# A change to a kernel

A Trainium2 kernel in raw Bass. Each change is traced through the code before it is run; then its result is given, and at the end why.

## The inputs

From the reference program:

~~~python
kernel_name = 'mk_prb_d1_jaxref_r2_8697a6'
~~~

The reference program's inputs, by name, type and shape:

~~~text
L0_attn_x: float32 [4, 1024, 1024]
L0_attn_Wq: float32 [1024, 1024]
L0_attn_bq: float32 [1024]
L0_attn_Wk: float32 [1024, 1024]
L0_attn_bk: float32 [1024]
L0_attn_Wv: float32 [1024, 1024]
L0_attn_bv: float32 [1024]
L0_attn_Wg: float32 [1024, 1024]
L0_attn_bg: float32 [1024]
L0_attn_Wo: float32 [1024, 1024]
L0_attn_bo: float32 [1024]
L0_attn_gn_w: float32 [1024]
L0_attn_gn_b: float32 [1024]
L0_attn_decay: float32 [16]
L0_ffn_weight: float32 [1024, 1024]
L0_ffn_bias: float32 [1024]
L0_ffn_x_tensor_scale: float32 []
~~~

## The kernel

This version passes the check below. Parts that the changes do not touch are left out, as marked.

~~~python
from contextlib import ExitStack
import numpy as np
import concourse.bass as bass
from concourse import mybir
F32 = mybir.dt.float32
F16 = mybir.dt.float16
BF16 = mybir.dt.bfloat16
I32 = mybir.dt.int32
ALU = mybir.AluOpType
ACT = mybir.ActivationFunctionType
AX_X = mybir.AxisListType.X
RMAX = bass.bass_isa.ReduceOp.max
ds = bass.ds
P = 128
BATCH, SEQ, E = 4, 1024, 1024
HEADS = 16
HD = E // HEADS
PAIRS = HEADS // 2
KT = E // P
HK = KT // 2
GROUP = 512
# ... lines 22 to 27 stand in the diff
EXP_BITS = 0x7F800000
F8_MAX, F4_MAX = 448.0, 6.0
RSQRT_SEED = 0x5F3759DF
ROOT_BIAS = float(127 << 22)
MATS = ("k", "v", "q", "g")
PREP = (("k", 0), ("v", 1), ("q", 0), ("g", 1))
START, FIRST_A, FIRST_B, SECOND, MIDDLE, TAIL = range(6)
FIRST = (FIRST_A, FIRST_B)
BODIES = (0, CH // 2, CH // 2, CH, CH * (GROUPS - 2), CH)
PER = {
    "mm0_full": (1, 4, 4, 5, 5, 1), "mm0_free": (1, 4, 4, 5, 5, 1),
    "mm1_full": (1, 4, 4, 5, 6, 1), "mm1_free": (1, 4, 4, 5, 6, 1),
    "t0_full": (4, 5, 5, 5, 5, 1), "t0_free": (5, 5, 5, 5, 5, 1),
    "t1_full": (4, 3, 3, 3, 4, 1), "t1_free": (5, 3, 3, 3, 4, 1),
    "scores_full": (0, 2, 2, 2, 2, 0), "probs_ready": (1, 2, 2, 2, 2, 0),
    "kq_split": (0, 4, 4, 4, 4, 0), "qdec_ready": (0, 2, 2, 2, 2, 0),
    "attn_full": (1, 2, 2, 2, 2, 0), "gstats": (0, 2, 2, 2, 2, 0), "normed": (1, 2, 2, 2, 2, 0),
    "gated": (1, 2, 2, 2, 2, 0), "y_ready": (1, 2, 2, 2, 2, 0),
    "xn_ready": (4, 1, 1, 1, 1, 0), "xq_ready": (1, 1, 1, 1, 1, 0),
    "xhi_ready": (8, 1, 1, 1, 1, 0), "xlo_ready": (1, 1, 1, 1, 1, 0), "xnT_ready": (4, 0, 0, 0, 0, 0),
    "f_max": (1, 2, 2, 0, 0, 0),
    "res_biased": (0, 0, 0, 1, 1, 1), "out_ready": (0, 0, 0, 1, 1, 1), "late_full": (0, 0, 0, 0, 0, 2), "late_added": (0, 0, 0, 0, 0, 2), "late_ready": (1, 0, 0, 0, 0, 1),
    "xqf_ready": (0, 0, 0, 2, 0, 0), "xqf_moved": (1, 0, 0, 2, 0, 0), "f_loaded": (0, 2, 2, 2, 0, 0),
    "o_hi": (0, 0, 2, 0, 0, 0), "o_lo": (0, 0, 2, 0, 0, 0),
    "xq_moved": (1, 1, 1, 1, 1, 0), "x_moved": (1, 2, 2, 2, 2, 0),
# ... lines 53 to 59 stand in the diff
PRIMED_ACT = ("mm0_free", "mm1_free", "t0_free", "t1_free", "normed")
PRIMED_DVE = ("probs_ready", "xq_ready", "f_max", "late_ready")
PRIMED_POOL = ("gated", "y_ready", "xlo_ready")
PRIMED_SP = ("out_stored", "late_stored", "xq_moved", "xqf_moved", "x_moved")
PRIMED = PRIMED_PE + PRIMED_ACT + PRIMED_DVE + PRIMED_POOL + PRIMED_SP
def at(name, phase, body, k):
    unit = 16 if name in DMA else 1
    if phase == START:
# ... lines 68 to 70 left out
def bank_uses(phase):
    t0 = ("k0", "u0", "v1", "u1", "g1")
    t1 = ("v0", "k1", "g0")
    return {n: (0, i + 1) for i, n in enumerate(t0)} | {n: (1, i + 1) for i, n in enumerate(t1)}
def mm_use(phase, u, n):
    if phase in FIRST and n % 2:
        return u + 1 if n == 1 else u + 3
    return 2 * u + 1 + n // 2
def ring_slot(phase, u, n):
    if phase in FIRST and n == 3:
        return (3, 0) if u == 0 else (1, 2)
    return n, u
def run_phase(eng, phase, body):
    if phase == MIDDLE:
        for g in range(GROUPS - 2):
            with eng.Fori(0, CH) as q:
                body(MIDDLE, q + g * CH, g % 2, q, g + 2)
    else:
        group = {FIRST_A: 0, FIRST_B: 0, SECOND: 1, TAIL: GROUPS}[phase]
        with eng.Fori(0, BODIES[phase]) as i:
            body(phase, i, group % 2, i + CH // 2 if phase == FIRST_B else i, group)
def build(nc, a):
    with ExitStack() as ctx:
        def sb(name, shape, dt=F32):
            return ctx.enter_context(nc.sbuf_tensor(name, shape, dt))
        def bank(name):
            return ctx.enter_context(nc.psum_tensor(name, [P, GROUP], F32))
        xnT = sb("xnT", [P, 2, 2, KT, GROUP], F16)
        yT = sb("yT", [P, 2, 2, PAIRS, GROUP], F16)
        wo = sb("wo", [P, 2, KT, E], F16)
        wf = sb("wf", [P, KT, E], BF16)
# ... lines 102 to 108 stand in the diff
        bias = sb("bias", [P, 4, PAIRS])
        gnp = sb("gnp", [P, 2, PAIRS])
        out_bias = sb("out_bias", [P, E])
        dec_h = sb("dec_h", [P, HEADS])
        dec_c = sb("dec_c", [P, PAIRS])
        cols = sb("cols", [P, 26])
        maxs = sb("maxs", [P, 34])
        alls = sb("alls", [P, 34])
        carry = sb("carry", [P, PAIRS, VW])
        kT = sb("kT", [P, GROUP])
        kparts = sb("kparts", [P, 2, GROUP], F16)
        qparts = sb("qparts", [P, 2, GROUP], F16)
        vT = sb("vT", [P, GROUP])
        qT = sb("qT", [P, GROUP])
        gate = sb("gate", [P, 2, GROUP])
# ... lines 124 to 130 stand in the diff
        gst = sb("gst", [P, 2 * CH, 6])
        xt = sb("xt", [P, E])
        xa = sb("xa", [P, GROUP])
        xm = sb("xm", [P, GROUP])
        xq = sb("xq", [P, E], BF16)
        xhl = sb("xhl", [P, 2, E], F16)
        ftile = sb("ftile", [P, E])
        xqf = sb("xqf", [P, E], BF16)
# ... lines 139 to 141 left out
        UP, DOWN, EXTRA, FMAX = 0, 6, 20, 25
# ... lines 143 to 145 left out
        x_ts, x_r6, w_ts, w_r6, ffn_scale, out_scale, bound, left, tmp = (col(12 + i) for i in range(9))
        kq_up, kq_down = {"k": col(21), "q": col(22)}, {"k": col(23), "q": col(24)}
        y_up, y_down = col(UP + 5), col(DOWN + 5)
        mm = [bank("mm0"), bank("mm1")]
        tp = [bank("tp0"), bank("tp1")]
        banks = {"mm0": mm[0], "mm1": mm[1], "t0": tp[0], "t1": tp[1]}
        four = ctx.enter_context(nc.psum_tensor("four", [P, 4, GROUP], F32))
        sc = [four[:, 0], four[:, 1]]
        ao = [four[:, 2], four[:, 3]]
        s = {name: ctx.enter_context(nc.semaphore(name)) for name in PER}
        const_in = ctx.enter_context(nc.semaphore("const_in"))
        staged = [ctx.enter_context(nc.semaphore(f"staged{j}")) for j in range(2)]
        bounded = ctx.enter_context(nc.semaphore("bounded"))
        bounded_too = ctx.enter_context(nc.semaphore("bounded_too"))
        row_max = ctx.enter_context(nc.semaphore("row_max"))
        all_max = ctx.enter_context(nc.semaphore("all_max"))
        scales = ctx.enter_context(nc.semaphore("scales"))
        s["scale_step"] = ctx.enter_context(nc.semaphore("scale_step"))
        hi_done = ctx.enter_context(nc.semaphore("hi_done"))
        lo_done = ctx.enter_context(nc.semaphore("lo_done"))
        stored = [ctx.enter_context(nc.semaphore(f"stored{j}")) for j in range(2)]
# ... lines 167 to 172 stand in the diff
        piece = [xqT[:].rearrange("p a b c d -> p (a b c d)").bitcast(F16)
                 .rearrange("p (r h x) -> p r h x", r=PAIRS, h=2),
                 xnT[:, 1].rearrange("p a b c -> p (a b c)").rearrange("p (r h x) -> p r h x", r=PAIRS, h=2)]
        half_of = lambda i, h: stage[PREP[i][1]][:, h * HK * E:(h + 1) * HK * E]
        NCONST = 12
        o_raw = [wf[:].rearrange("p a b -> p (a b)").bitcast(F32),
                 yT[:, 1].rearrange("p a b c -> p (a b c)").bitcast(F32)]
        QUARTER = KT * E // 4
# ... lines 181 to 186 stand in the diff
        @block.sync
        def _(sp):
            for name in PRIMED_SP:
                sp.sem_inc(s[name], 16)
            def load_stage(i):
                sp.dma_start(stage[PREP[i][1]], a["w_" + PREP[i][0]]).then_inc(staged[PREP[i][1]], 16)
            def store_parts(i):
                for h in range(2):
                    sp.wait_ge(hi_done, 2 * i + h + 1)
                    sp.wait_ge(lo_done, 2 * i + h + 1)
                    sp.dma_start(wring[:, i, :, h * HK:(h + 1) * HK, :].rearrange("p b k x -> p b (k x)"),
                                 piece[h][:, 0]).then_inc(s["w_" + MATS[i]], 16)
                    for r in range(PAIRS + 1):
                        dst = a["parts"][i, r].rearrange("p (b y x) -> p b y x", b=2, y=2)[:, :, h, :]
                        sp.dma_start(dst, piece[h][:, r % PAIRS]).then_inc(stored[h], 16)
# ... lines 202 to 208 stand in the diff
            load_stage(0)
            load_stage(1)
            def body(phase, i, parity, q, group):
                w = waiter(sp, phase, i)
                rows = ds(group * GROUP - GROUP + q * P, P) if phase not in FIRST else None
                f_rows = [a["w_f"][ds(q * (2 * P) + j * P, P), :] for j in range(2)]
                def load_x(ahead):
                    first = group * GROUP + GROUP + q * P + ahead * P
                    sp.dma_start(xt[:], a["x"][ds(first, P), :]).then_inc(s["x_loaded"], 16)
                def load_f(j):
                    sp.dma_start(ftile[:], f_rows[j]).then_inc(s["f_loaded"], 16)
                def move_x_parts():
                    w("xlo_ready", 1)
                    for j in range(2):
                        sp.dma_start(xnT[:, 1 - parity, j, :, ds(q * P, P)], xhl[:, j, :], transpose=True)\
                          .then_inc(s["x_moved"], 16)
                def move_x():
                    sp.dma_start(xqT[:, 1 - parity, ds(q, 1)].rearrange("p a k t -> p (a k) t"), xq[:],
                                 transpose=True).then_inc(s["xq_moved"], 16)
                def move_f(j):
                    w("xqf_ready", j + 1)
                    sp.dma_start(wf[:, :, ds(q * (2 * P) + j * P, P)], xqf[:], transpose=True)\
                      .then_inc(s["xqf_moved"], 16)
                def load_slice(u, n, into=None):
# ... lines 233 to 239 left out
                    sp.dma_start(wring[:, slot].rearrange("p a b c -> p (a b c)"),
                                 a["parts"][n, ds(q * 2 + nxt, 1)].rearrange("a p n -> p (a n)"))\
                      .then_inc(s["w_" + MATS[slot]], 16)
                if phase == TAIL:
                    w("attn_full", 0)
                    w("res_biased", 0)
                    sp.dma_start(late_res, a["x"][rows, :]).then_inc(s["res_loaded"], 16)
                    w("late_stored", 0)
                    sp.wait_ge(s["x_loaded"], at("x_loaded", TAIL, 0, 0))
                    sp.dma_start(xt[:], a["out"][ds(q * P, P), :]).then_inc(s["x_loaded"], 16)
                    w("late_ready", 1)
                    sp.dma_start(a["out"][ds(q * P, P), :], xt[:]).then_inc(s["late_stored"], 16)
                    w("out_ready", 1)
                    sp.dma_start(a["out"][rows, :], res[:]).then_inc(s["out_stored"], 16)
                    return
                if phase in FIRST:
# ... lines 256 to 270 left out
                    if phase == FIRST_A:
                        for h in range(2):
                            sp.dma_start(o_raw[h][:, ds(i * QUARTER, QUARTER)],
                                         a["w_o"][:, ds(i * QUARTER + h * 2 * QUARTER, QUARTER)])\
# ... lines 275 to 287 left out
                sp.dma_start(res[:], a["x"][rows, :]).then_inc(s["res_loaded"], 16)
                if phase == SECOND:
# ... lines 290 to 306 left out
                    sp.dma_start(a["out"][rows, :], res[:]).then_inc(s["out_stored"], 16)
# ... lines 308 to 317 left out
                sp.dma_start(a["out"][rows, :], res[:]).then_inc(s["out_stored"], 16)
# ... lines 319 to 325 left out
            for phase in (FIRST_B, SECOND, MIDDLE, TAIL):
# ... lines 327 to 331 left out
        def _(pool):
            for name in PRIMED_POOL:
                pool.sem_inc(s[name], 1)
# ... lines 335 to 348 left out
            def body(phase, i, parity, q, group):
# ... lines 350 to 354 left out
                def decay_q(u):
                    w("kq_split", 2 * u + 2)
                    factor = qfac[:, ds(q * 2 + u, 1), :].broadcast_to([P, CH, P])
                    nc.gpsimd.tensor_tensor(qT[:].rearrange("p (c t) -> p c t", c=CH),
                                            qT[:].rearrange("p (c t) -> p c t", c=CH), factor,
                                            ALU.mult).then_inc(s["qdec_ready"], 1)
                def gate_y(u):
# ... lines 362 to 364 left out
                    hi, lo = (yT[:, parity, j, ds(q * 2 + u, 1), :].rearrange("p a t -> p (a t)") for j in range(2))
# ... lines 366 to 381 left out
                split(1, kT, kparts)
                split(2, qT, qparts)
                decay_q(0)
                x_lo()
                split(3, kT, kparts)
                if phase == MIDDLE:
                    add_biases()
                split(4, qT, qparts)
                decay_q(1)
                gate_y(0)
                if phase == SECOND:
# ... lines 393 to 397 left out
            pool.wait_ge(s["f_max"], at("f_max", SECOND, 0, 0))
            nc.gpsimd.partition_all_reduce(alls[:, FMAX:FMAX + KT], maxs[:, FMAX:FMAX + KT],
                                           P, RMAX).then_inc(all_max, 1)
            for phase in (SECOND, MIDDLE, TAIL):
                run_phase(pool, phase, body)
        @block.scalar
        def _(act):
            for name in PRIMED_ACT:
# ... lines 406 to 416 stand in the diff
                                     tp[bank][:].rearrange("p (k t) -> p k t", k=HK),
                                     ACT.Copy).then_inc(s["xhi_ready"], 1)
            def bound_weight(i):
                j = PREP[i][1]
                act.wait_ge(staged[j], 16 * sum(n == j for _, n in PREP[:i + 1]))
                for c in range(2):
                    if i or c:
# ... lines 424 to 427 left out
            def split_hi(i):
                act.wait_ge(scales, i + 1)
                for h in range(2):
# ... lines 431 to 435 left out
                    nc.scalar.activation(dst, src, ACT.Copy, scale=col(UP + i)).then_inc(hi_done, 1)
# ... lines 437 to 444 left out
            def square_o(w, q):
# ... lines 446 to 448 left out
                for h in range(2):
                    nc.scalar.activation(squares[:, ds(q * QUARTER + h * (2 * QUARTER), QUARTER)],
                                         o_raw[h][:, ds(q * QUARTER, QUARTER)], ACT.Square,
                                         accum_out=maxs[:, ds(q * 2 + (4 * 4 + h), 1)]).then_inc(bounded, 1)
            def split_o_hi(i, h):
                if h == 0:
                    act.wait_ge(scales, 5)
                nc.scalar.activation(wo[:, 0, ds(i * 2 + h * HK, 2), :].rearrange("p a b -> p (a b)"),
                                     o_raw[h][:, ds(i * QUARTER, QUARTER)], ACT.Copy,
                                     scale=col(UP + 4)).then_inc(s["o_hi"], 1)
            def body(phase, i, parity, q, group):
                w = waiter(act, phase, i)
                uses = bank_uses(phase)
                def pair(u):
                    return ds(q * 2 + u, 1)
                def evacuate(u, n):
                    use = mm_use(phase, u, n)
                    w(f"mm{n % 2}_full", use)
                    dst = (kT[:], vT[:], qT[:], gate[:, u])[n]
# ... lines 468 to 471 left out
                    if n % 2 == 0:
                        nc.scalar.activation((kparts, None, qparts)[n][:, 0], mm[0][:], ACT.Identity,
                                             bias=bias[:, n, pair(u)], scale=down[MATS[n]])
                    nc.scalar.activation(dst, mm[n % 2][:], ACT.Silu if n == 3 else ACT.Identity,
                                         bias=bias[:, n, pair(u)], scale=down[MATS[n]])\
# ... lines 477 to 481 left out
                def decay_k(u):
                    bk, use = uses[f"k{u}"]
                    w(f"t{bk}_full", use)
                    for h in range(2):
                        last = nc.scalar.activation(
                            kn[:, :, h, :], tp[bk][:].rearrange("p (c h d) -> p c h d", c=CH, h=2)[:, :, h, :],
                            ACT.Copy, scale=kfac[:, ds(q * 4 + 2 * u + h, 1)])
                    last.then_inc(s[f"t{bk}_free"], 1)
                def copy_v(u):
                    bk, use = uses[f"v{u}"]
                    w(f"t{bk}_full", use)
                    nc.scalar.activation(v1[:, :, :, 0:HD], tp[bk][:].rearrange("p (c h d) -> p c h d", c=CH, h=2),
                                         ACT.Copy).then_inc(s[f"t{bk}_free"], 1)
                def normalize(u):
                    w("gstats", u + 1)
                    for c in range(CH):
                        for h in range(2):
                            g = h * CH + c
                            last = nc.scalar.activation(
                                work[:, c * P + h * HD:c * P + (h + 1) * HD], ao[h][:, c * VW:c * VW + HD],
                                ACT.Identity, bias=gs[:, 1, g:g + 1], scale=gs[:, 4, g:g + 1])
                    last.then_inc(s["normed"], 1)
                def affine(u):
# ... lines 505 to 507 left out
                    nc.scalar.activation(gn[:], tp[bk][:],
                                         ACT.Identity, bias=gnp[:, 1, pair(u)], scale=gnp[:, 0, pair(u)])\
# ... lines 510 to 516 left out
                if phase not in FIRST:
# ... lines 518 to 528 left out
                if phase in FIRST:
# ... lines 530 to 539 left out
            for phase in (FIRST_A, FIRST_B, SECOND, MIDDLE):
                run_phase(act, phase, body)
        @block.vector
        def _(dve):
            for name in PRIMED_DVE:
                dve.sem_inc(s[name], 1)
            here = {"phase": START, "body": 0, "n": 0}
            def then(ins):
                here["n"] += 1
                if here["phase"] is None:
                    ins.then_inc(s["scale_step"], 1)
                    dve.wait_ge(s["scale_step"], here["n"])
                else:
                    ins.then_inc(s["step"], 1)
                    dve.wait_ge(s["step"], at("step", here["phase"], here["body"], here["n"]))
# ... lines 555 to 557 left out
            def rsqrt(y, v, t):
                then(V.tensor_scalar(t.bitcast(I32), v.bitcast(I32), 1, None, ALU.logical_shift_right))
                then(V.tensor_scalar(y.bitcast(I32), t.bitcast(I32), -1.0, float(RSQRT_SEED), ALU.mult, ALU.add))
# ... lines 561 to 564 left out
            def layernorm(x):
                for h in range(2):
                    last = V.bn_stats(ls[:, 6 * h:6 * h + 6], x[:, h * GROUP:(h + 1) * GROUP])
                then(last)
# ... lines 569 to 586 left out
            def half(tile, h):
                return tile[:, h * GROUP:(h + 1) * GROUP]
            def quantize_half(tile, h, out=xq, done="xq_ready"):
                blocks = lambda z: z.rearrange("p (n b) -> p n b", b=BLK)
                b, r = (qs[:, j, h * NB:(h + 1) * NB].unsqueeze(2).broadcast_to([P, NB, BLK]) for j in (3, 4))
                then(V.tensor_tensor(blocks(xa[:]), blocks(half(tile, h)), r, ALU.mult))
                then(V.tensor_scalar(xa[:], xa[:], F4_MAX, -F4_MAX, ALU.min, ALU.max))
                then(V.tensor_scalar(xm[:].bitcast(I32), xa[:].bitcast(I32), EXP_BITS, None, ALU.bitwise_and))
                then(V.tensor_scalar(xm[:], xm[:], 1.0, 1.5 * 2.0 ** 22, ALU.max, ALU.mult))
                then(V.tensor_tensor(xa[:], xa[:], xm[:], ALU.add))
                then(V.tensor_tensor(xa[:], xa[:], xm[:], ALU.subtract))
                last = V.tensor_tensor(blocks(half(out, h)), blocks(xa[:]), b, ALU.mult)
                if h:
                    last.then_inc(s[done], 1)
                else:
                    then(last)
            def x_lo(w, parity, q, bk, use, k0, which):
                w("xhi_ready", which)
                last = V.tensor_tensor(xnT[:, parity, 1, k0:k0 + HK, ds(q * P, P)],
                                       tp[bk][:].rearrange("p (k t) -> p k t", k=HK),
                                       xnT[:, parity, 0, k0:k0 + HK, ds(q * P, P)], ALU.subtract)
                last.then_inc(s[f"t{bk}_free"], 1)
            def x_lo_last(w, parity, q, bk, which, done):
                w("xhi_ready", which)
                V.tensor_tensor(xnT[:, parity, 1, HK:KT, ds(q * P, P)],
                                tp[bk][:].rearrange("p (k t) -> p k t", k=HK),
                                xnT[:, parity, 0, HK:KT, ds(q * P, P)], ALU.subtract).then_inc(s["xnT_ready"], 1)
# ... lines 614 to 630 left out
            def prepare(i):
# ... lines 632 to 635 left out
                if m == "q":
                    then(V.tensor_scalar(down["q"], down["q"], HD ** -0.5, None, ALU.mult))
                if m in "kq":
                    largest_root(i)
                    then(V.tensor_scalar(tmp, tmp, float(E) * (1 if m == "k" else HD ** -0.5),
                                         extra_max(3 + "kq".index(m)), ALU.mult, ALU.add))
                    power_scales(kq_up[m], kq_down[m])
# ... lines 643 to 648 left out
            def split_o_lo(i, h, w):
                w("o_hi", h + 1)
                hi, lo = (wo[:, j, ds(i * 2 + h * HK, 2), :].rearrange("p a b -> p (a b)") for j in range(2))
                V.scalar_tensor_tensor(lo, o_raw[h][:, ds(i * QUARTER, QUARTER)], col(UP + 4), hi,
# ... lines 653 to 663 left out
            for t in range(CH):
                dve.wait_ge(x_in[t], 16)
                for h in range(2):
                    last = V.bn_stats(stats[:, 12 * t + 6 * h:12 * t + 6 * h + 6], xs[t][:, h * GROUP:(h + 1) * GROUP])
            then(last)
            V.memset(ls[:, 19:20], 0.0)
            for t in range(CH):
                last = V.bn_aggr(mv[:, t, :], stats[:, 12 * t:12 * t + 12])
            then(last)
# ... lines 673 to 678 left out
            V.memset(state[:], 0.0)
            then(V.memset(v1[:], 1.0))
            then(V.tensor_scalar(x_r6, x_ts, F4_MAX, None, ALU.mult))
            then(V.reciprocal(x_r6, x_r6))
            then(V.tensor_scalar(bias[:, 2, :], bias[:, 2, :], HD ** -0.5, None, ALU.mult))
            for j, src in enumerate((gnp[:, 0, :], gnp[:, 1, :], bias[:, 3, :], bias[:, 0, :], bias[:, 2, :])):
                last = V.tensor_reduce(maxs[:, EXTRA + j:EXTRA + j + 1], src, AX_X, ALU.max,
                                       apply_absolute_value=True)
            last.then_inc(row_max, 1)
# ... lines 688 to 691 left out
            prepare(1)
            w = waiter(dve, START, 0)
            for t in range(CH):
                x_lo(w, 0, t, 1, t + 1, 0, 2 * t + 1)
                x_lo_last(w, 0, t, 0, 2 * t + 2, t + 1)
            split_lo(1)
            dve.wait_ge(tables, 1)
            dve.wait_ge(bias_sum, 1)
# ... lines 700 to 709 stand in the diff
            largest_root(3)
            then(V.tensor_scalar(bound, extra_max(0), HD ** 0.5, extra_max(1), ALU.mult, ALU.add))
            then(V.tensor_scalar(tmp, tmp, float(E), extra_max(2), ALU.mult, ALU.add))
            then(V.tensor_scalar(tmp, tmp, 1.0, None, ALU.add))
            then(V.tensor_tensor(tmp, bound, tmp, ALU.mult))
            power_scales(y_up, y_down)
            then(V.tensor_scalar(gnp[:], gnp[:], y_up, None, ALU.mult))
            assert here["n"] == PER["step"][START], ("start", here["n"])
# ... lines 718 to 724 left out
            def body(phase, i, parity, q, group):
# ... lines 726 to 728 left out
                if phase == TAIL:
                    w("x_loaded", 1)
                    w("late_full", 2)
                    for h in range(2):
                        V.scalar_tensor_tensor(half(xt, h), sc[h], ffn_scale, half(xt, h), ALU.mult, ALU.add)\
# ... lines 734 to 736 left out
                    emit_half(w, 0, "mm0", 1)
                    emit_linear(w, 0, "mm1", 1)
                    emit_half(w, 1, "t0", 1)
                    emit_linear(w, 1, "t1", 1, "t0", 1)
                    emit_done(w, "t1_free", 1)
                    assert here["n"] == PER["step"][phase], (phase, here["n"])
                    return
                def mask_scores(u):
# ... lines 745 to 752 stand in the diff
                    bk, use = uses[f"u{u}"]
                    w(f"t{bk}_full", use)
# ... lines 755 to 767 stand in the diff
                    w("normed", u)
                    d, m, m2, clip, y, t, v = (gs[:, j, :] for j in range(7))
                    part = lambda j: gst[:, :, j:j + 1].rearrange("p g x -> p (g x)")
                    for h in range(2):
                        for c in range(CH):
                            g = h * CH + c
                            last = V.bn_stats(gst[:, g, :], ao[h][:, c * VW:c * VW + HD])
                    then(last)
                    sums = four[:, 2:4, 0:CH * VW].rearrange("p h (c x) -> p h c x", c=CH)[:, :, :, HD]
# ... lines 777 to 783 left out
                    then(V.scalar_tensor_tensor(v, m2, 1.0 / HD, d, ALU.mult, ALU.add))
                    then(V.tensor_tensor(v, v, clip, ALU.add))
                    rsqrt(y, v, t)
                    V.scalar_tensor_tensor(m, m, -0.5, y, ALU.mult, ALU.mult).then_inc(s["gstats"], 1)
                def find_f_max(j):
                    w("f_loaded", j + 1)
                    V.tensor_reduce(maxs[:, ds(q * 2 + (FMAX + j), 1)], ftile[:], AX_X, ALU.max,
                                    apply_absolute_value=True).then_inc(s["f_max"], 1)
                def f_half(h):
                    quantize_half(ftile, h, xqf, "xqf_ready")
                def f_scales(j):
                    w("f_loaded", j + 1)
                    quantize_scales(ftile, w_ts, w_r6)
                    w("xqf_moved", j)
                w("x_loaded", 0)
                layernorm(xt[:])
                w("xn_ready", 1)
                quantize_scales(xt, x_ts, x_r6)
                w("xq_moved", 0)
                quantize_half(xt, 0)
# ... lines 804 to 814 stand in the diff
                if phase == FIRST_B:
                    split_o_lo(i, 0, w)
# ... lines 817 to 827 stand in the diff
                group_norm(1)
                if phase == SECOND:
                    emit_half(w, 0, "mm0", 5)
                    emit_half(w, 1, "mm1", 5)
                    emit_done(w, "mm1_free", 5)
                    f_half(1)
                if phase == MIDDLE:
                    emit_half(w, 1, "t1", 4)
                    emit_linear(w, 1, "mm1", 6, "t1", 4)
                    emit_done(w, "mm1_free", 6)
                if phase in FIRST:
                    find_f_max(1)
                if phase == MIDDLE and parity == 0:
                    for _ in range(2):
                        then(V.tensor_copy(ls[:, 17:18], ls[:, 15:16]))
                assert here["n"] == PER["step"][phase], (phase, here["n"])
# ... lines 844 to 867 left out
            for phase in (SECOND, MIDDLE, TAIL):
                run_phase(dve, phase, body)
        @block.tensor
        def _(pe):
            for name in PRIMED_PE:
                pe.sem_inc(s[name], 1)
            MM = nc.tensor.matmul
            def transpose_x(w, bk, use, k0, x=xt):
                w(f"t{bk}_free", use - 1)
                for k in range(HK):
                    last = nc.tensor.transpose(tp[bk][:, k * P:(k + 1) * P],
                                               x[:, (k0 + k) * P:(k0 + k + 1) * P], ident[:])
                last.then_inc(s[f"t{bk}_full"], 1)
# ... lines 881 to 886 left out
            def finish_half(w, parity, q, h, bank, use):
                w(f"{bank}_free", use - 1)
                out = banks[bank]
                y = yT[:, 1 - parity]
                n = 0
                for k in range(KT):
                    for yj, wj in ((0, 0), (0, 1), (1, 0)):
                        last = MM(out[:], y[:, yj, k, ds(q * P, P)],
                                  wo[:, wj, k, h * GROUP:(h + 1) * GROUP], start=(n == 0), stop=(n == 3 * KT - 1))
                        n += 1
                last.then_inc(s[f"{bank}_full"], 1)
            def linear(out, parity, q, h):
                xs = xqT[:, 1 - parity, ds(q, 1)].rearrange("p a k t -> p (a k) t")
                for k in range(KT):
                    last = MM(out, xs[:, k, :], wf[:, k, h * GROUP:(h + 1) * GROUP],
                              start=(k == 0), stop=(k == KT - 1))
                return last
            def finish_linear(w, parity, q, h, bank, use):
                w(f"{bank}_free", use - 1)
                linear(banks[bank][:], parity, q, h).then_inc(s[f"{bank}_full"], 1)
            def body(phase, i, parity, q, group, last_g=True):
                w = waiter(pe, phase, i)
                uses = bank_uses(phase)
                def transpose_g(u, back=0):
                    bk, use = uses[f"g{u}"]
                    w("normed", u + 1 - 2 * back)
                    w(f"t{bk}_free", use - 1 - 5 * back)
                    for c in range(CH):
                        last = nc.tensor.transpose(tp[bk][:, c * P:(c + 1) * P], work[:, c * P:(c + 1) * P], ident[:])
                    last.then_inc(s[f"t{bk}_full"], 1)
                if phase == TAIL:
                    pe.wait_ge(s["xq_moved"], i * 16 + at("xq_moved", TAIL, 0, 1 - CH))
                    w("late_ready", 0)
                    linear(sc[0], 1 - parity, q, 0).then_inc(s["late_full"], 1)
                    if last_g:
                        transpose_g(1, 1)
                    linear(sc[1], 1 - parity, q, 1).then_inc(s["late_full"], 1)
                    finish_linear(w, parity, q, 0, "mm1", 1)
                    finish_linear(w, parity, q, 1, "t1", 1)
                    pe.wait_ge(s["y_ready"], at("y_ready", TAIL, 0, 0))
                    finish_half(w, parity, q, 0, "mm0", 1)
                    finish_half(w, parity, q, 1, "t0", 1)
                    return
                def project(u, n):
                    use = mm_use(phase, u, n)
                    slot, turn = ring_slot(phase, u, n)
                    w("w_" + MATS[slot], turn)
                    w(f"mm{n % 2}_free", use - 1)
                    j = 0
                    for k in range(KT):
                        for wj, xj in ((0, 0), (0, 1), (1, 0)):
                            last = MM(mm[n % 2][:], wring[:, slot, wj, k, :], xnT[:, parity, xj, k, :],
                                      start=(j == 0), stop=(j == 3 * KT - 1))
                            j += 1
                    last.then_inc(s[f"mm{n % 2}_full"], 1)
                def transpose_kv(u, which, src, evacuated):
                    bk, use = uses[f"{which}{u}"]
                    w(f"mm{evacuated}_free", mm_use(phase, u, evacuated))
                    w(f"t{bk}_free", use - 1)
                    for c in range(CH):
                        last = nc.tensor.transpose(tp[bk][:, c * P:(c + 1) * P], src[:, c * P:(c + 1) * P], ident[:])
                    last.then_inc(s[f"t{bk}_full"], 1)
# ... lines 949 to 960 stand in the diff
                    for which in "kv":
# ... lines 962 to 996 stand in the diff
                if phase not in FIRST:
# ... lines 998 to 1027 stand in the diff
            pe.wait_ge(s["o_lo"], at("o_lo", SECOND, 0, 0))
            run_phase(pe, SECOND, body)
            pe.wait_ge(s["xqf_moved"], at("xqf_moved", MIDDLE, 0, 0))
            run_phase(pe, MIDDLE, body)
            for i in range(BODIES[TAIL]):
                body(TAIL, i, 0, i, GROUPS, last_g=(i == 0))
def kernel(**inputs):
    import concourse.bacc as bacc
    from concourse.bass_utils import run_bass_kernel_spmd
    g = {k: np.asarray(v) for k, v in inputs.items()}
    p = "L0_attn_"
    def parts_order(w):
        return np.ascontiguousarray(w.reshape(2, HK, P, PAIRS, P).transpose(2, 0, 3, 1, 4)).reshape(P, -1)
    def rows_order(w):
        return np.ascontiguousarray(w.reshape(KT, P, E).transpose(1, 0, 2)).reshape(P, -1)
# ... lines 1043 to 1048 stand in the diff
        "x": np.concatenate([g[p + "x"].reshape(BATCH * SEQ, E), g[p + "x"].reshape(BATCH * SEQ, E)[:GROUP + P]]),
        "w_k": parts_order(g[p + "Wk"]), "w_v": parts_order(g[p + "Wv"]),
        "w_q": parts_order(g[p + "Wq"]), "w_g": parts_order(g[p + "Wg"]),
        "w_f": np.ascontiguousarray(g["L0_ffn_weight"]), "w_o": rows_order(g[p + "Wo"]),
        "bias": feature_columns(g[p + "bk"], g[p + "bv"], g[p + "bq"], g[p + "bg"]),
        "gnp": feature_columns(g[p + "gn_w"], g[p + "gn_b"]),
        "bo": np.ascontiguousarray(np.broadcast_to(g[p + "bo"], (P, E))),
        "bf": np.ascontiguousarray(np.broadcast_to(g["L0_ffn_bias"], (P, E))),
        "ts": np.ascontiguousarray(np.broadcast_to(g["L0_ffn_x_tensor_scale"], (P, 1))),
# ... lines 1058 to 1067 stand in the diff
    fed = {}
    for name, v in arrays.items():
        fed["in_" + name] = v
        a[name] = nc.dram_tensor("in_" + name, v.shape, mybir.dt.from_np(v.dtype), kind="ExternalInput").ap()
    a["parts"] = nc.dram_tensor("parts", (4, PAIRS + 1, P, 2 * KT * P), F16, kind="Internal").ap()
    a["out"] = nc.dram_tensor("out", (BATCH * SEQ, E), F32, kind="ExternalOutput").ap()
    build(nc, a)
    r = run_bass_kernel_spmd(nc, [fed], core_ids=[0])
    return r.results[0]["out"].reshape(BATCH, SEQ, E)
~~~

## The check

Each version is built for the chip and then run in the instruction-level simulator with its race detector on. The run must end, and the outputs must be finite and agree with the reference within bounds. A version can fail by a data race, a semaphore race, a deadlock, NaN or inf, wrong values, a read of memory that it has not written, or a refusal by the build. The simulator fills memory that was never written with NaN and refuses most reads of bytes that still belong to an earlier tile.

## Change 1, to the kernel above

~~~diff
--- before.py
+++ after.py
@@ -22,6 +22,8 @@
 CH = GROUP // P
 GROUPS = BATCH * SEQ // GROUP
 VW = HD + 1
+SUB = 64
+SUBS = GROUP // SUB
 BLK = 16
 NB = GROUP // BLK
 EPS = 1e-5
@@ -53,7 +55,7 @@
     "o_in": (0, 2, 0, 0, 0, 0), "x_loaded": (1, 1, 1, 1, 1, 1), "res_loaded": (0, 0, 0, 1, 1, 1),
     "out_stored": (1, 0, 0, 1, 1, 1), "late_stored": (1, 0, 0, 0, 0, 1),
     "w_k": (2, 2, 2, 2, 2, 0), "w_v": (2, 3, 3, 2, 2, 0), "w_q": (2, 2, 2, 2, 2, 0), "w_g": (2, 1, 1, 2, 2, 0),
-    "step": (85, 74, 74, 120, 76, 0),
+    "step": (85, 82, 82, 128, 84, 0),
 }
 DMA = {"xq_moved", "xqf_moved", "f_loaded", "x_moved", "o_in", "x_loaded", "res_loaded", "out_stored", "late_stored", "w_k", "w_v", "w_q", "w_g"}
 PRIMED_PE = ("mm0_full", "mm1_full", "attn_full")
@@ -102,7 +104,7 @@
         wring = sb("wring", [P, 4, 2, KT, P], F16)
         xqT = sb("xqT", [P, 2, CH, KT, P], BF16)
         ident = sb("ident", [P, P])
-        dmask = sb("dmask", [P, HEADS, P])
+        dmask = sb("dmask", [P, HEADS, SUB])
         qfac = sb("qfac", [P, PAIRS, P])
         kfac = sb("kfac", [P, HEADS])
         lam = sb("lam", [P, PAIRS])
@@ -124,7 +126,7 @@
         kn = sb("kn", [P, CH, 2, HD])
         v1 = sb("v1", [P, CH, 2, VW])
         probs = sb("probs", [P, 2, CH, P])
-        state = sb("state", [P, CH, VW])
+        state = sb("state", [P, SUBS, VW])
         gn = sb("gn", [P, GROUP])
         work = sb("work", [P, GROUP])
         gs = sb("gs", [P, 7, 2 * CH])
@@ -167,6 +169,7 @@
         tables = ctx.enter_context(nc.semaphore("tables"))
         x_in = [ctx.enter_context(nc.semaphore(f"x_in{j}")) for j in range(CH)]
         bias_sum = ctx.enter_context(nc.semaphore("bias_sum"))
+        pe_turn = ctx.enter_context(nc.semaphore("pe_turn"))
         v_ones = ctx.enter_context(nc.semaphore("v_ones"))
         stage = [yT[:].rearrange("p a b c d -> p (a b c d)").bitcast(F32),
                  wo[:].rearrange("p a b c -> p (a b c)").bitcast(F32)]
@@ -181,6 +184,12 @@
         xs = [xt[:], probs[:].rearrange("p a b c -> p (a b c)")]
         xs += [wring[:, n].rearrange("p a b c -> p (a b c)").bitcast(F32) for n in (2, 3)]
         late_res = probs[:].rearrange("p a b c -> p (a b c)")
+        def increment(bk, k):
+            c = k // 2
+            if k % 2 == 0:
+                return tp[bk][:, c * VW:(c + 1) * VW]
+            first = CH * SUB + c % 2 * VW
+            return sc[c // 2][:, first:first + VW]
         block = ctx.enter_context(nc.Block())
         def waiter(eng, phase, body):
             return lambda name, k: eng.wait_ge(s[name], at(name, phase, body, k))
@@ -202,7 +211,7 @@
             for t in range(CH):
                 sp.dma_start(xs[t], a["x"][t * P:(t + 1) * P, :]).then_inc(x_in[t], 16)
             for dst, name in ((ident[:], "ident"), (dec_h[:], "dec_h"),
-                              (dec_c[:], "dec_c"), (work[:, 0:P], "ages"), (xa[:, 0:P], "causal"),
+                              (dec_c[:], "dec_c"), (work[:, 0:SUB], "ages"), (xa[:, 0:SUB], "causal"),
                               (xa[:, P:2 * P], "pos"), (left, "left"), (bias[:], "bias"),
                               (gnp[:], "gnp"), (out_bias[:], "bo"), (res[:], "bf"), (x_ts, "ts")):
                 sp.dma_start(dst, a[name]).then_inc(const_in, 16)
@@ -406,11 +415,11 @@
                 act.sem_inc(s[name], 1)
             act.wait_ge(const_in, 16 * NCONST)
             for h in range(HEADS):
-                nc.scalar.activation(dmask[:, h, :], work[:, 0:P], ACT.Exp, scale=dec_h[:, h:h + 1])
+                nc.scalar.activation(dmask[:, h, :], work[:, 0:SUB], ACT.Exp, scale=dec_h[:, h:h + 1])
             for r in range(PAIRS):
                 nc.scalar.activation(qfac[:, r, :], xa[:, P:2 * P], ACT.Exp, scale=dec_c[:, r:r + 1])
             nc.scalar.activation(kfac[:], dec_h[:], ACT.Exp, scale=left)
-            nc.scalar.activation(lam[:], dec_c[:], ACT.Exp, scale=float(P)).then_inc(tables, 1)
+            nc.scalar.activation(lam[:], dec_c[:], ACT.Exp, scale=float(SUB)).then_inc(tables, 1)
             def copy_x_hi(w, parity, q, bank, use, k0):
                 w(f"t{bank}_full", use)
                 nc.scalar.activation(xnT[:, parity, 0, k0:k0 + HK, ds(q * P, P)],
@@ -700,10 +709,10 @@
             bound_weight(2)
             prepare(2)
             split_lo(2)
-            then(V.tensor_scalar(xa[:, 0:P], xa[:, 0:P], kq_down["k"], kq_down["q"], ALU.mult, ALU.mult))
+            then(V.tensor_scalar(xa[:, 0:SUB], xa[:, 0:SUB], kq_down["k"], kq_down["q"], ALU.mult, ALU.mult))
             V.tensor_scalar(kfac[:], kfac[:], kq_down["k"], None, ALU.mult)
             V.tensor_scalar(qfac[:], qfac[:], kq_down["q"], None, ALU.mult)
-            then(V.tensor_tensor(dmask[:], dmask[:], xa[:, 0:P].unsqueeze(1).broadcast_to([P, HEADS, P]), ALU.mult))
+            then(V.tensor_tensor(dmask[:], dmask[:], xa[:, 0:SUB].unsqueeze(1).broadcast_to([P, HEADS, SUB]), ALU.mult))
             bound_weight(3)
             prepare(3)
             split_lo(3)
@@ -745,8 +754,9 @@
                     w("scores_full", u + 1)
                     w("attn_full", u)
                     for h in range(2):
-                        factor = dmask[:, ds(q * 4 + 2 * u + h, 1), :].broadcast_to([P, CH, P])
-                        last = V.tensor_tensor(probs[:, h], sc[h].rearrange("p (c t) -> p c t", c=CH), factor,
+                        factor = dmask[:, ds(q * 4 + 2 * u + h, 1), :].broadcast_to([P, CH, SUB])
+                        last = V.tensor_tensor(probs[:, h, :, 0:SUB],
+                                               sc[h][:, 0:CH * SUB].rearrange("p (c t) -> p c t", c=CH), factor,
                                                ALU.mult)
                     last.then_inc(s["probs_ready"], 1)
                 def states(u):
@@ -755,13 +765,13 @@
                     decay = lam[:, ds(q * 2 + u, 1)]
                     pair = carry[:, ds(q * 2 + u, 1), :].rearrange("p a x -> p (a x)")
                     if parity == 0:
-                        then(V.tensor_copy(state[:, 1], tp[bk][:, 0:VW]))
+                        then(V.tensor_copy(state[:, 1], increment(bk, 0)))
                     else:
                         then(V.tensor_copy(state[:, 0], pair))
-                    for c in range(1 if parity == 0 else 0, CH - 1):
-                        then(V.scalar_tensor_tensor(state[:, c + 1], state[:, c], decay, tp[bk][:, c * VW:(c + 1) * VW],
+                    for k in range(1 if parity == 0 else 0, SUBS - 1):
+                        then(V.scalar_tensor_tensor(state[:, k + 1], state[:, k], decay, increment(bk, k),
                                                     ALU.mult, ALU.add))
-                    V.scalar_tensor_tensor(pair, state[:, CH - 1], decay, tp[bk][:, (CH - 1) * VW:CH * VW],
+                    V.scalar_tensor_tensor(pair, state[:, SUBS - 1], decay, increment(bk, SUBS - 1),
                                            ALU.mult, ALU.add).then_inc(s[f"t{bk}_free"], 1)
                 def group_norm(u):
                     w("attn_full", u + 1)
@@ -804,11 +814,12 @@
                 quantize_half(xt, 1)
                 if phase == SECOND:
                     f_scales(0)
+                mask_scores(0)
+                if phase == SECOND:
                     f_half(0)
-                mask_scores(0)
-                states(0)
                 if phase in FIRST:
                     find_f_max(0)
+                states(0)
                 if phase == SECOND:
                     f_half(1)
                 group_norm(0)
@@ -817,11 +828,11 @@
                 if phase == SECOND:
                     f_scales(1)
                 mask_scores(1)
-                states(1)
+                if phase == SECOND:
+                    f_half(0)
                 if phase == FIRST_B:
                     split_o_lo(i, 1, w)
-                if phase == SECOND:
-                    f_half(0)
+                states(1)
                 if phase == MIDDLE:
                     emit_half(w, 0, "mm0", 5)
                     emit_linear(w, 0, "mm1", 5)
@@ -949,12 +960,15 @@
                 def scores(u):
                     w("kq_split", 2 * u + 2)
                     w("probs_ready", u)
+                    pe.sem_inc(pe_turn, 1)
                     for c in range(CH):
-                        for h in range(2):
-                            r, t = slice(h * HD, (h + 1) * HD), slice(c * P, (c + 1) * P)
-                            for kj, qj in ((0, 0), (0, 1), (1, 0)):
-                                last = MM(sc[h][:, t], kparts[r, kj, t], qparts[r, qj, t],
-                                          start=(kj + qj == 0), stop=(kj == 1))
+                        for kj, qj in ((0, 0), (0, 1), (1, 0)):
+                            for par in range(2):
+                                for h in range(2):
+                                    r, out = slice(h * HD, (h + 1) * HD), slice(par * SUB, (par + 1) * SUB)
+                                    at_t = slice(c * P + par * SUB, c * P + (par + 1) * SUB)
+                                    last = MM(sc[h][out, c * SUB:(c + 1) * SUB], kparts[r, kj, at_t],
+                                              qparts[r, qj, at_t], start=(kj + qj == 0), stop=(kj == 1))
                     last.then_inc(s["scores_full"], 1)
                 def state_increments(u):
                     bk, use = uses[f"u{u}"]
@@ -962,35 +976,40 @@
                         b, n = uses[f"{which}{u}"]
                         w(f"t{b}_free", n)
                     w(f"t{bk}_free", use - 1)
-                    for c in range(CH):
+                    pe.sem_inc(pe_turn, 1)
+                    for k in range(SUBS):
+                        rows, c = slice(k % 2 * SUB, (k % 2 + 1) * SUB), k // 2
                         for h in range(2):
-                            last = MM(tp[bk][h * HD:(h + 1) * HD, c * VW:(c + 1) * VW], kn[:, c, h, :], v1[:, c, h, :],
+                            last = MM(increment(bk, k)[h * HD:(h + 1) * HD], kn[rows, c, h, :], v1[rows, c, h, :],
                                       start=True, stop=True)
                     last.then_inc(s[f"t{bk}_full"], 1)
-                def attend(u):
+                tokens = lambda k: slice(k % 2 * SUB, (k % 2 + 1) * SUB)
+                columns = lambda k: slice(k // 2 * VW, (k // 2 + 1) * VW)
+                def attend_within(u):
+                    w("normed", u)
+                    w("probs_ready", u + 1)
+                    pe.sem_inc(pe_turn, 1)
+                    for k in range(SUBS):
+                        for h in range(2):
+                            MM(ao[h][tokens(k), columns(k)], probs[tokens(k), h, k // 2, 0:SUB],
+                               v1[tokens(k), k // 2, h, :], start=(k < 2), stop=False, skip_group_check=True)
+                def attend_earlier(u):
                     w("qdec_ready", u + 1)
-                    w("probs_ready", u + 1)
                     b, n = uses[f"u{u}"]
                     w(f"t{b}_free", n)
-                    w("normed", u)
-                    earlier = [c for c in range(CH) if not (parity == 0 and c == 0)]
-                    columns = lambda c: slice(c * VW, (c + 1) * VW)
-                    for c in earlier:
+                    pe.sem_inc(pe_turn, 1)
+                    for k in range(1 if parity == 0 else 0, SUBS):
                         for h in range(2):
                             r = slice(h * HD, (h + 1) * HD)
-                            MM(ao[h][:, columns(c)], qT[r, c * P:(c + 1) * P], state[r, c],
-                               start=(c == earlier[0]), stop=False, skip_group_check=True)
-                    for c in range(CH):
-                        for h in range(2):
-                            last = MM(ao[h][:, columns(c)], probs[:, h, c, :], v1[:, c, h, :],
+                            last = MM(ao[h][tokens(k), columns(k)], qT[r, k * SUB:(k + 1) * SUB], state[r, k],
                                       start=False, stop=True, skip_group_check=True)
                     last.then_inc(s["attn_full"], 1)
                 pe.wait_ge(s["xnT_ready"], CH)
                 pe.wait_ge(s["x_moved"], group * (CH * 2 * 16) + 16)
                 project(0, 0)
+                project(0, 1)
                 if last_g:
                     transpose_g(1, 1)
-                project(0, 1)
                 transpose_kv(0, "k", kT, 0)
                 project(0, 2)
                 transpose_kv(0, "v", vT, 1)
@@ -998,30 +1017,37 @@
                     project(0, 3)
                 project(1, 0)
                 scores(0)
+                project(1, 1)
                 state_increments(0)
-                project(1, 1)
-                attend(0)
+                attend_within(0)
                 transpose_kv(1, "k", kT, 0)
                 project(1, 2)
+                attend_earlier(0)
                 transpose_kv(1, "v", vT, 1)
-                project(0 if phase in FIRST else 1, 3)
-                transpose_g(0)
+                if phase in FIRST:
+                    scores(1)
+                    project(0, 3)
+                    state_increments(1)
+                    attend_within(1)
+                    project(1, 3)
+                    transpose_g(0)
+                    attend_earlier(1)
+                    return
+                project(1, 3)
                 scores(1)
-                state_increments(1)
-                if phase in FIRST:
-                    project(1, 3)
-                    attend(1)
-                    return
                 pe.wait_ge(s["y_ready"], group * (2 * CH) + 1)
                 finish_half(w, parity, q, 0, "mm0", 5)
+                transpose_g(0)
+                state_increments(1)
+                attend_within(1)
                 if phase == MIDDLE:
                     finish_linear(w, parity, q, 0, "mm1", 5)
-                attend(1)
-                if phase == MIDDLE:
                     finish_half(w, parity, q, 1, "t1", 4)
-                    finish_linear(w, parity, q, 1, "mm1", 6)
                 else:
                     finish_half(w, parity, q, 1, "mm1", 5)
+                attend_earlier(1)
+                if phase == MIDDLE:
+                    finish_linear(w, parity, q, 1, "mm1", 6)
             for i in range(BODIES[FIRST_A]):
                 body(FIRST_A, i, 0, i, 0, last_g=(i > 0))
             run_phase(pe, FIRST_B, body)
@@ -1043,6 +1069,7 @@
     def feature_columns(*vs):
         return np.ascontiguousarray(np.stack([v.reshape(PAIRS, P).T for v in vs], 1))
     idx = np.arange(P)
+    sub = idx % SUB
     decay = g[p + "decay"]
     f32 = np.float32
     arrays = {
@@ -1058,10 +1085,10 @@
         "dec_h": np.ascontiguousarray(np.broadcast_to(decay, (P, HEADS))),
         "dec_c": np.ascontiguousarray(np.repeat(decay.reshape(PAIRS, 2).T, HD, axis=0)),
         "ident": np.eye(P, dtype=f32),
-        "ages": np.maximum(idx[None, :] - idx[:, None], 0).astype(f32),
-        "causal": (idx[None, :] >= idx[:, None]).astype(f32),
-        "pos": np.broadcast_to(idx.astype(f32), (P, P)).copy(),
-        "left": (P - idx).astype(f32).reshape(P, 1),
+        "ages": np.maximum(sub[None, :SUB] - sub[:, None], 0).astype(f32),
+        "causal": (sub[None, :SUB] >= sub[:, None]).astype(f32),
+        "pos": np.broadcast_to(sub.astype(f32), (P, P)).copy(),
+        "left": (SUB - sub).astype(f32).reshape(P, 1),
     }
     nc = bacc.Bacc("TRN2", target_bir_lowering=False, num_devices=1, dynamic_dma_scratch_size=1024)
     a = {}
~~~

### Trace

1. Hunks in order.
- SUB=64, SUBS=8; `step` becomes 82/82/128/84.
- `dmask` is [P,16,64]; `state` gets 8 slots.
- New semaphore `pe_turn`; new `increment(bk,k)`: even k in the tp bank, odd k in the `sc` banks at column 256 and up.
- Loads of `ages` and `causal`, the `dmask` build and the mask multiply narrow to 64; the scale in `lam` becomes 64.
- `mask_scores` and `states` are rewritten for subchunks; `f_half`, `find_f_max` and `split_o_lo` move around `states`.
- PE: `scores` and `state_increments` are rewritten; `attend` splits into `attend_within` and `attend_earlier`; the body is reordered.
- Host arrays `ages`, `causal`, `pos`, `left` become modulo 64.

2. Step counts. For parity 0, `states` makes 1 copy plus k=1..6, so 7 `then` calls against 3 before. For parity 1 it makes 1+7=8 against 4. That is +4 per u and +8 per body: 74→82, 120→128, 76→84. The asserts agree. START keeps 85, since no `then` is added there.

3. Mathematics. `left` = 64-s, `pos` = t, `lam` = exp(64·decay). A key in the preceding subchunk gets 64-s+t, which is its age. Within a subchunk `ages` is t-s, masked by `causal`. The narrowed `xa[:, 0:SUB]` takes the `causal` factor and broadcasts to [P,16,64], matching `dmask`. Values close.

4. Operands. `scores` has K=64 on rows of h and M=64 at partitions par*64; columns run c*64, up to 256. Mask reads `sc[h][:, 0:256]` and writes `probs[..., 0:64]`; `attend_within` reads only `0:SUB`. Odd increments: first = 256 or 321, ending at 386 ≤ 512. Even ones end at 260 in tp. `state[:,0]` at parity 0 is never read, since both loops start at 1. No unwritten read appears.

5. Written bits. In `scores`, for one c, the starts for par 0 and par 1 lie in different quadrants; the three products accumulate before the next c starts. In `attend_within`, `start=(k < 2)` clears quadrants 0-1, then 2-3, per bank; k≥2 finds clear bits and overwrites. `attend_earlier` adds with start=False onto set bits. The Trainium skill (PSUM) says groups in different quadrants of one bank are independent, so this closes.

6. Row tiles. In `state_increments`, even k uses rows 0:64 and writes tp; odd k uses rows 64:128 and writes sc, so the two row tiles have separate banks. `attend_within` pairs row half with output half, thus different quadrants. `pe_turn` is incremented but never waited on, so it orders no other engine.

7. Are `sc` increments safe against the next `scores`? `attend_earlier(0)` waits `w(f"t{b}_free", n)`, which `states(0)` raises after its last read, and `scores(1)` is issued later. The same holds from `attend_earlier(1)` to the next body. Closed.

8. Are `sc` increments safe against `mask_scores`? PE runs scores(0), project(1,1), state_increments(0). For u=0, `uses` gives k0=(0,1), v0=(1,1), u0=(0,2). The waits are t0_free 1, t1_free 1 and t0_free 1; ACT raises all of these in `decay_k(0)` and `copy_v(0)`. None is `probs_ready` 1. Meanwhile DVE in `mask_scores(0)` reads `sc[0]` and `sc[1]`, columns 0:256, all 128 partitions, and raises `probs_ready` only afterwards. PE then writes columns 256:386 of the same two banks. The first wait on `probs_ready` u+1 is in `attend_within`, after the increments.

9. Does something else order them? project(1,1) waits `mm1_free` 2, an ACT evacuation; `w_v` comes from SP. For u=1, u1=(0,4): the waits are t1_free 2 (`decay_k`), t0_free 3 (`copy_v`). `transpose_g(0)` waits `normed` 1, which follows group_norm(0), and that precedes mask_scores(1) on DVE. No printed wait places mask_scores before the increments. A delay of 24 matmuls is time, not order; DVE can be behind in its layernorm and quantize work. Bytes are disjoint, but the PSUM page of the Trainium skill says a TensorE write beside a VectorE access in one bank and quadrant collides even at disjoint columns.

10. Moved reads of `qT`. Before, attend(0) preceded project(1,2). Now PE runs project(1,2), then `attend_earlier(0)`, which reads `qT[r, ...]`. ACT's `evacuate(1,2)` waits `mm0_full` use 4, raised by project(1,2), and writes `qT`. PE issue order formerly protected `qT`; that protection is gone. Lines 468 to 471 of `evacuate`, and the ACT body order, are left out. An `attn_full` wait there, or normalize(0) ahead of this evacuation, would order it; nothing printed does. The old order needed neither for `qT`.

11. Other single buffers. `kn`: increments(0) precede `transpose_kv(1,"k")`, whose full count gates `decay_k(1)`. `v1`: attend_within(0) precedes the v transpose that gates `copy_v(1)`. `probs`: mask_scores(1) waits `attn_full` 1, after both attends. `ao`: attend_within waits `normed` u. These close.

12. Deadlock. MIDDLE PE: finish_half mm0, transpose_g(0), increments(1), attend_within(1), finish_linear mm1 5, finish_half t1 4, attend_earlier(1), finish_linear mm1 6. DVE emits mm0 5 and mm1 5 after states(1), before group_norm(1), so mm1_free 5 arrives. t1_free 3 comes from the g0 evacuation after transpose_g(0). In FIRST, project(1,3) needs only the evacuation of (0,3). No cycle shows in printed lines; the ACT order is unseen.

13. Weighing. Arithmetic, counts and bits agree. Two accesses lack an order in the printed lines: PE increments into the `sc` banks beside mask_scores, and ACT's `qT` write beside attend_earlier(0). The first rests on fully printed waits and arises already in the first body; the second depends partly on left-out lines. Both would show as a data race, expected in the first FIRST_A bodies.

Verdict before the run: it fails with a data race (chance of passing: 36 in 100).

### Result

The version failed with a data race.

~~~text
PsumBankConflict: PSUM bank conflict (core 0): PE WRITE(four) and the earlier PE WRITE(four) both use PSUM bank 4, partitions 0-31, and nothing orders them: the earlier instruction is PE instruction #181 and engine PE is only synchronized with PE instructions through #112. PSUM collision: two Tensor Engine matmuls from different row tiles (stationary operands at SBUF partitions 0 and 64, tiling mode 64x64) write the same PSUM bank quadrant (partitions 0-63 and 0-63) without ordering. The PE array runs different row tiles of one tiling mode concurrently; on trn2 this is NRT error 1004 (PSUM_COLLISION) at 4 or more fp32 columns per matmul and silently wrong sums at 1-2 columns.
Prior Instruction I-9486 :  PE Matmult out=[dt.float32@four_set+192:[[2048, 64], [1, 64]]] in=[dt.float16@qparts_set+384:[[1024, 64], [1, 64]], dt.float16@kparts_set+896:[[1024, 64], [1, 64]]] start_tensor_calc=False stop_tensor_calc=True tile_size=(64, 64) tile_position=(0, 0) 
Current Instruction I-9522 :  PE Matmult out=[dt.float32@four_set+256:[[2048, 64], [1, 65]]] in=[dt.float32@v1_set+33280:[[520, 64], [1, 65]], dt.float32@kn_set+32768:[[512, 64], [1, 64]]] start_tensor_calc=True stop_tensor_calc=True tile_size=(64, 64) tile_position=(64, 0) 
~~~

## Trying a fix

PE #181 (I-9486) is `scores(0)`, `c` 3, `par` 0, `h` 0: row tile 0 into `sc[0]`, bank 4. I-9522 is the increment for `k` 1, `h` 0: row tile 64, same quadrants, column 256. Step 6 missed this pair. `increment` puts odd `k` into `sc`; the waits reach only #112, and `pe_turn` is never awaited. `probs_ready` `u + 1` orders the scores and, unlike `scores_full`, the mask's reads too.

The same slip: `attend_within` uses row tile `k % 2`, `attend_earlier` row tile `h`, and they meet in `ao[0]`'s upper and `ao[1]`'s lower half without order. A completion count is needed. Step 10's `qT` overwrite, with no guard seen in the printed lines, gets an `attn_full` wait before ACT writes.

~~~diff
--- before.py
+++ after.py
@@ -42,5 +42,5 @@
     "t0_full": (4, 5, 5, 5, 5, 1), "t0_free": (5, 5, 5, 5, 5, 1),
     "t1_full": (4, 3, 3, 3, 4, 1), "t1_free": (5, 3, 3, 3, 4, 1),
-    "scores_full": (0, 2, 2, 2, 2, 0), "probs_ready": (1, 2, 2, 2, 2, 0),
+    "scores_full": (0, 2, 2, 2, 2, 0), "probs_ready": (1, 2, 2, 2, 2, 0), "within_full": (0, 2, 2, 2, 2, 0),
     "kq_split": (0, 4, 4, 4, 4, 0), "qdec_ready": (0, 2, 2, 2, 2, 0),
     "attn_full": (1, 2, 2, 2, 2, 0), "gstats": (0, 2, 2, 2, 2, 0), "normed": (1, 2, 2, 2, 2, 0),
@@ -482,4 +482,6 @@
                         nc.scalar.activation((kparts, None, qparts)[n][:, 0], mm[0][:], ACT.Identity,
                                              bias=bias[:, n, pair(u)], scale=down[MATS[n]])
+                    if n == 2:
+                        w("attn_full", u)
                     nc.scalar.activation(dst, mm[n % 2][:], ACT.Silu if n == 3 else ACT.Identity,
                                          bias=bias[:, n, pair(u)], scale=down[MATS[n]])\
@@ -972,4 +974,5 @@
                     last.then_inc(s["scores_full"], 1)
                 def state_increments(u):
+                    w("probs_ready", u + 1)
                     bk, use = uses[f"u{u}"]
                     for which in "kv":
@@ -992,7 +995,9 @@
                     for k in range(SUBS):
                         for h in range(2):
-                            MM(ao[h][tokens(k), columns(k)], probs[tokens(k), h, k // 2, 0:SUB],
-                               v1[tokens(k), k // 2, h, :], start=(k < 2), stop=False, skip_group_check=True)
+                            last = MM(ao[h][tokens(k), columns(k)], probs[tokens(k), h, k // 2, 0:SUB],
+                                      v1[tokens(k), k // 2, h, :], start=(k < 2), stop=False, skip_group_check=True)
+                    last.then_inc(s["within_full"], 1)
                 def attend_earlier(u):
+                    w("within_full", u + 1)
                     w("qdec_ready", u + 1)
                     b, n = uses[f"u{u}"]
~~~

`probs_ready` follows the mask, which follows `scores_full`, so the increments come after both users of the banks. `within_full` rises twice per body, as `scores_full` does, and orders the two attend parts. The mask needs no increment of its own `u`, and `attend_earlier(0)` needs nothing from the evacuation of (1, 2), so no cycle appears. The remaining risk is another order lost by the reordering, behind left-out ACT or Pool lines; passing is likelier than not. Chance of passing: 77 in 100.

The patched version passed the check.

The run confirms that the scores, the increments and both attend parts are ordered; no single wait was tested alone, and the patched version was not run on a chip. The waits cure the fault. The ACT wait on `attn_full` guesses at left-out lines: more order than any message asked for. No message reports the pair of the two attend parts either; `within_full` rests on the printed code alone. `attend_within`'s own `probs_ready` wait is now redundant and can go.

## Why change 1 failed

The rule, in the message: different row tiles of one tiling mode may not write one bank quadrant unordered. Before the change, `scores` and the earlier-state products kept row tile `h` in bank `h`, and increments stayed in `tp`.

Chip harm from the reported pair is unclear: the Trainium skill (TensorE) has matmuls complete in program order, and 24 full-array matmuls lie between. DVE's unordered read was a real collision hazard.

The trace in hindsight. Steps 8 and 9 found the missing wait but set PE against DVE; the reported pair is PE against PE. The DVE pair was unordered too, and `probs_ready` closes it.

Step 6 compared row tiles only inside each function.

Step 11 closes `ao` too widely: `normed` orders its earlier readers before `attend_within`, but nothing orders the two attend parts. The `t{b}_free` wait of `attend_earlier` follows the increments, which PE issues before `attend_within`, so it does not cover `attend_within`.

Step 10 leaned on left-out ACT lines. No message reports a `qT` race, and the patched version adds a wait there, so step 13's second access is not shown to be a fault.

Two details are wrong without effect on the verdict. Step 9's `mm1_free` 2 holds only in SECOND and MIDDLE: in the FIRST phases `mm_use` gives `project(1, 1)` use 2, so it waits for `mm1_free` 1, still an ACT evacuation. Step 12's `project(1, 3)` in FIRST also waits for `w_v` 2, by `ring_slot`.

To carry over. When matmuls are split into row tiles, list for each PSUM bank quadrant which stationary row tile writes it across all functions, and between writers from different row tiles of one tiling mode require a wait that follows the first writer's completion, or an explicit drain.
